# Linear-attention convolution block, causal attention, then an absmax-scaled feed-forward network

A Trainium2 kernel in raw Bass, and a series of changes to it. Each change is traced through the code, then its result is given.

The kernel runs three blocks over 32 images: `conv_block`, `causal_attention` over 192 heads, and `project_and_ffn` over groups of six entries. In the first two, each engine runs its own software pipeline through `_pipeline`, in which `on(s)` selects the item that is s steps behind and many SBUF tiles have two or four slots. The attention block spreads the BF16 parts of queries and keys that `conv_block` packed, transposes them through the PSUM bank `turned`, subtracts a row maximum, and passes exponentials through the ring `PR` to `values`. Inside each block, semaphores that count finished items, units or tiles order the hand-overs between engines, and also the reuse of slots and PSUM banks.

## The inputs

The reference program's inputs, by name, type and shape:

~~~text
x: float32 [32, 96, 32, 32]
L0_conv_qkv_w: float32 [96, 288]
L0_conv_proj_w: float32 [96, 96]
L0_conv_proj_b: float32 [96]
L0_conv_ln_g: float32 [96]
L0_conv_ln_b: float32 [96]
L0_conv_fc1_w: float32 [96, 384]
L0_conv_fc1_b: float32 [384]
L0_conv_fc2_w: float32 [384, 96]
L0_conv_fc2_b: float32 [96]
L1_attn_Wk: float32 [96, 96]
L1_attn_Wq: float32 [96, 96]
L1_attn_Wv: float32 [96, 96]
L1_attn_Wp: float32 [96, 96]
L1_attn_bp: float32 [96]
L1_ffn_W1: float32 [384, 96]
L1_ffn_b1: float32 [384]
L1_ffn_W2: float32 [96, 384]
L1_ffn_b2: float32 [96]
~~~

## The kernel

This version passes the check below. Parts that the changes do not touch are left out, as marked.

~~~python
import concourse.bass as bass
from concourse import mybir
from contextlib import ExitStack
import math
FP32 = mybir.dt.float32
BF16 = mybir.dt.bfloat16
U32 = mybir.dt.uint32
ALU = mybir.AluOpType
ACT = mybir.ActivationFunctionType
AX = mybir.AxisListType
BATCH, C, SIDE = 32, 96, 32
L = SIDE * SIDE
P = 128
TILES = L // P
BANK = 512
HIDDEN = 4 * C
CHUNKS = HIDDEN // P
GN_CH = C // 32
LIN_HEADS, LIN_DIM = 8, C // 8
HEADS, HD = 6, C // 6
ROWS = L * C // HD
NHEADS = BATCH * HEADS
PW = 3 * HD // 2
PACK = PW + HD + PW
STACK = 6 * HD
GROUPS = 5
GB = BATCH // GROUPS
QB, QEPS = 128.0, 1e-5
NEG = -1.0e30
def _bcast(ap, axis, n):
    ap = ap.unsqueeze(axis)
    shape = list(ap.shape)
    shape[axis] = n
    return ap.broadcast_to(shape)
def _above(sem_wait, sem, value):
    if not isinstance(value, int) or value > 0:
        sem_wait(sem, value)
def _constants(nc, ctx):
    def sb(name, shape, dt=FP32):
        return ctx.enter_context(nc.sbuf_tensor(name, shape, dt))
# ... lines 41 to 63 left out
def prepare(nc, w, A):
    ctx = ExitStack()
    with ctx:
        def sb(name, shape, dt=FP32):
            return ctx.enter_context(nc.sbuf_tensor(name, shape, dt))
        def sem(name):
            return ctx.enter_context(nc.semaphore(name))
# ... lines 71 to 96 left out
        bank = [ctx.enter_context(nc.psum_tensor(f"prep{i}", [P, BANK], FP32)) for i in range(8)]
# ... lines 98 to 120 left out
        NLOADS = len(loads)
        MADE = 16
        with nc.Block() as block:
            @block.sync
            def _(sp):
                with nc.allow_non_contiguous_dma(reason="bias columns, once"):
                    for dst, src in loads:
                        sp.dma_start(dst, src).then_inc(loaded, 16)
                sp.wait_ge(loaded, 16 * NLOADS)
# ... lines 130 to 209 left out
            def _(pe):
                pe.wait_ge(step, 9)
                idn = w["ident"]
                pe.matmul(bank[0][0:C, 0:HIDDEN], w["centre"][:, :], g_fc1[:, :], start=True, stop=True)
                for k in range(CHUNKS):
                    pe.matmul(bank[1][:, k:k + 1], fc1_raw[:, k * P:(k + 1) * P], lnb[:, :], start=True, stop=True)
                pe.transpose(bank[2][0:C, 0:C], w["w_lin"][:, 0:C], idn[0:C, 0:C])
                for k in range(CHUNKS):
                    pe.transpose(bank[3][0:C, k * P:(k + 1) * P], fc2_raw[:, k, :], idn[:, :])
                pe.matmul(bank[4][0:C, 0:1], w["proj"][:, :], fc2b[:, :], start=True, stop=True)
                pe.matmul(bank[5][0:C, 0:4 * C], w["centre"][:, :], attn_raw[:, :], start=True, stop=True)
                for k in range(CHUNKS):
                    pe.transpose(bank[6][0:C, k * P:(k + 1) * P], w1_raw[:, k, :], idn[:, :])
                for k in range(CHUNKS):
                    mm = pe.transpose(bank[7][:, k * C:(k + 1) * C], w2_raw[:, k * P:(k + 1) * P], idn[0:C, 0:C])
                mm.then_inc(products, 1)
                pe.wait_ge(step, 20)
                for k in range(CHUNKS):
                    pe.matmul(bank[0][:, k * C:(k + 1) * C], fc2_t[:, k * P:(k + 1) * P], w["proj"][:, :],
                              start=True, stop=True)
                pe.matmul(bank[1][0:C, 0:GROUPS], ones1[:, 0:C], s1[:, :], start=True, stop=True)
                pe.matmul(bank[2][:, 0:GROUPS], ones2[:, :], sp2[:, :], start=True, stop=True).then_inc(products, 1)
def _pipeline(eng, body, items, stages, unroll):
    first = -(-(stages + 2) // unroll) * unroll
    count = (items - first) // unroll
    last = first + count * unroll
    def peeled(i):
        body(i, i % unroll, i // unroll, lambda s: 0 <= i - s < items)
    for i in range(first):
        peeled(i)
    with eng.Fori(0, count) as k:
        for r in range(unroll):
            body(k * unroll + (first + r), r, k + first // unroll, lambda s: True)
    for i in range(last, items + stages - 1):
        peeled(i)
def _dmas(lap, slot, back, slots):
    return (lap + ((slot - back) // slots + 1)) * 16
def conv_block(nc, w, x_in, x1, rows):
    with ExitStack() as ctx:
        def sb(name, shape, dt=FP32):
            return ctx.enter_context(nc.sbuf_tensor("cb_" + name, shape, dt))
        def sem(name):
            return ctx.enter_context(nc.semaphore("cb_" + name))
        X = sb("x", [C, 2, L])
        XR = sb("x_again", [C, 2, L])
        X1 = sb("x1", [C, 2, L])
        XS = sb("xs", [C, 2, L])
        STATS = sb("stats", [C, 2, 6])
        MV = sb("mean_var", [C, 4])
        GS = sb("group_stats", [C, 4])
        GV = sb("group_var", [C, 3])
        QKV = sb("qkv", [P, 2, TILES, 4 * C])
        SQ = sb("squares", [P, TILES, 3 * C])
        NS = sb("norm_sums", [P, TILES, 16])
        NR = sb("norm_roots", [P, 2, TILES, 16])
        VS = sb("var_sums", [P, TILES])
        VR = sb("var_roots", [P, TILES])
        KR = sb("k_scale", [P, TILES, 8])
        XRS = sb("x_scale", [P, TILES])
        KH = sb("k_hat", [P, 2, TILES, C])
        XN = sb("xn", [P, 2, TILES, C])
        QV = sb("q_norm_v", [P, 2, TILES, C])
        O = sb("o", [P, TILES, C])
        OSQ = sb("o_squares", [P, TILES, C])
        OS = sb("o_sums", [P, TILES * 8])
        OR = sb("o_roots", [P, TILES * 8])
        OI = sb("o_scale", [P, TILES * 8])
        OH = sb("o_hat", [P, TILES, C])
        AM = sb("attn_matrix", [C, C])
        MM = sb("query_matrix", [C, C])
        XNT = sb("xn_t", [C, L])
        OHT = sb("o_hat_t", [C, L])
        HT = sb("hidden_t", [P, 2, CHUNKS, L])
        AQKV = sb("a_qkv", [P, 2, TILES, 3 * C])
        ASQ = sb("a_squares", [P, TILES, C])
        AVS = sb("a_var_sums", [P, TILES])
        AVR = sb("a_var_roots", [P, TILES])
        ASC = sb("a_scale", [P, 2, TILES])
        AQK = sb("a_qk", [P, TILES * HEADS, 2, HD])
        AR1 = sb("a_rest", [P, TILES * HEADS, 2, HD])
        PK = sb("packed", [P, 2, TILES * HEADS, PACK], U32)
        def part(slot, n):
            return PK[:, slot, :, :].bitcast(BF16).rearrange("p r (m d) -> p r m d", d=HD)[:, :, n:n + 6:5, :]
        pq, pt, pf, po = (ctx.enter_context(nc.psum_tensor("cb_ps_" + n, [P, 2 * BANK], FP32))
                          for n in ("qkv", "turn", "hidden", "out"))
        KV, M_, G_ = po[0:C, 0:C], po[0:C, C:2 * C], po[0:C, 2 * C:2 * C + 3]
# ... lines 296 to 304 left out
        S = {n: sem(n) for n in names}
        def halves(ps):
            return ps[:, :].rearrange("p (a n) -> p a n", a=2)[:, :, 0:4 * C]
        with nc.Block() as block:
            @block.sync
            def _(sp):
                def body(i, r, lap, on):
                    if on(0):
                        _above(sp.wait_ge, S["xs_ready"], i - 1)
                        sp.dma_start(X[:, r, :], x_in[i]).then_inc(x_loaded[r], 16)
                    if on(3):
                        _above(sp.wait_ge, S["x1_ready"], i - 4)
                        sp.dma_start(XR[:, (r + 1) % 2, :], x_in[i - 3]).then_inc(xr_loaded[(r + 1) % 2], 16)
                    if on(4):
                        sp.wait_ge(S["x1_ready"], i - 3)
                        sp.dma_start(x1[i - 4], X1[:, r, :]).then_inc(x1_stored[r], 16)
                    if on(7):
                        sp.wait_ge(S["low_ready"], i - 6)
                        sp.dma_start(rows[i - 7].rearrange("(t p) n -> p t n", p=P),
                                     PK[:, (r + 1) % 2, :, :].rearrange("p (t j) n -> p t (j n)", j=HEADS)
                                     ).then_inc(rows_stored[(r + 1) % 2], 16)
                _pipeline(sp, body, BATCH, 8, 2)
                for r in range(2):
                    sp.wait_ge(x1_stored[r], 16 * (BATCH // 2))
                    sp.wait_ge(rows_stored[r], 16 * (BATCH // 2))
            @block.vector
            def _(dve):
                def body(i, r, lap, on):
# ... lines 333 to 379 left out
                    if on(1):
                        dve.wait_ge(S["squares"], 2 * i)
                        dve.tensor_reduce(VS[:, :], SQ[:, :, 2 * C:3 * C], AX.X, ALU.add)
                        dve.tensor_reduce(NS[:, :, :],
                                          SQ[:, :, 0:2 * C].rearrange("p t (h d) -> p t h d", d=LIN_DIM),
                                          AX.X, ALU.add).then_inc(S["norm_sums"], 1)
                        dve.wait_ge(S["norm_roots"], 2 * i)
                        dve.reciprocal(XRS[:, :], VR[:, :]).then_inc(S["norm_scales"], 1)
                        dve.reciprocal(KR[:, :, :], NR[:, q, :, 8:16]).then_inc(S["norm_scales"], 1)
                        dve.wait_ge(S["norm_scales"], 2 * i)
                        dve.tensor_tensor(XN[:, q, :, :], QKV[:, q, :, 3 * C:4 * C], _bcast(XRS[:, :], 2, C),
                                          ALU.mult).then_inc(S["xn_ready"], 1)
                        dve.tensor_tensor(KH[:, q, :, :].rearrange("p t (h d) -> p t h d", d=LIN_DIM),
                                          QKV[:, q, :, C:2 * C].rearrange("p t (h d) -> p t h d", d=LIN_DIM),
                                          _bcast(KR[:, :, :], 3, LIN_DIM), ALU.mult).then_inc(S["khat_ready"], 1)
                    if on(3):
                        dve.wait_ge(S["out_done"], i - 2)
                        dve.wait_ge(xr_loaded[q], _dmas(lap, r, 3, 2))
                        _above(dve.wait_ge, x1_stored[q], _dmas(lap, r, 5, 2))
                        _above(dve.wait_ge, S["a_psum"], TILES * (i - 4))
                        dve.scalar_tensor_tensor(out=X1[:, q, :], in0=po[0:C, :], scalar=w["out_bias"][:, 0:1],
                                                 in1=XR[:, q, :], op0=ALU.add, op1=ALU.add).then_inc(S["x1_ready"], 1)
                    if on(2):
                        dve.wait_ge(S["u_done"], i - 1)
                        dve.wait_ge(S["qv_ready"], i - 1)
                        _above(dve.wait_ge, S["ohat_ready"], i - 2)
                        dve.scalar_tensor_tensor(out=O[:, :, :].rearrange("p (a t) c -> p a (t c)", a=2),
                                                 in0=QV[:, r, :, :].rearrange("p (a t) c -> p a (t c)", a=2),
                                                 scalar=0.5, in1=halves(pf), op0=ALU.mult,
                                                 op1=ALU.add).then_inc(S["o_ready"], 1)
                    if on(0):
                        dve.wait_ge(S["gn_std"], i + 1)
                        dve.reciprocal(GV[:, 2:3], GV[:, 1:2]).then_inc(S["gn_scale"], 1)
                        dve.wait_ge(S["gn_scale"], i + 1)
                        _above(dve.wait_ge, S["u_done"], i - 1)
                        dve.tensor_scalar(XS[:, r, :], X[:, r, :], GS[:, 0:1], GV[:, 2:3], ALU.subtract,
                                          ALU.mult).then_inc(S["xs_ready"], 1)
                _pipeline(dve, body, BATCH, 7, 2)
            @block.gpsimd
            def _(pool):
                def body(i, r, lap, on):
                    q = (r + 1) % 2
                    if on(3):
                        pool.wait_ge(S["o_scale"], i - 2)
                        _above(pool.wait_ge, S["oht_psum"], i - 3)
                        pool.tensor_tensor(OH[:, :, :].rearrange("p t (h d) -> p (t h) d", d=LIN_DIM),
                                           O[:, :, :].rearrange("p t (h d) -> p (t h) d", d=LIN_DIM),
                                           _bcast(OI[:, :], 2, LIN_DIM), ALU.mult).then_inc(S["ohat_ready"], 1)
                    if on(5):
                        pool.wait_ge(S["a_scale"], i - 4)
                        _above(pool.wait_ge, rows_stored[q], _dmas(lap, r, 7, 2))
                        v = PK[:, q, :, PW:PW + HD].bitcast(FP32).rearrange("p (t j) d -> p t j d", j=HEADS)
                        pool.tensor_tensor(v, AQKV[:, q, :, 2 * C:3 * C].rearrange("p t (j d) -> p t j d", d=HD),
                                           _bcast(_bcast(ASC[:, q, :], 2, HEADS), 3, HD),
                                           ALU.mult).then_inc(S["v_ready"], 1)
                        pool.wait_ge(S["high_ready"], i - 4)
                        _above(pool.wait_ge, S["low_ready"], i - 5)
# ... lines 437 to 445 left out
            def _(act):
                def body(i, r, lap, on):
# ... lines 448 to 454 left out
                    if on(6):
                        act.wait_ge(S["rest_ready"], i - 5)
                        act.activation(part(r, 1), AR1[:, :, :, :], ACT.Copy).then_inc(S["mid_ready"], 1)
                    if on(5):
                        act.wait_ge(S["a_sums"], i - 4)
# ... lines 460 to 464 left out
                    if on(1):
                        for t in range(TILES):
                            act.wait_ge(S["qkv_psum"], 8 * (i - 1) + t + 1)
                            act.activation(QKV[:, q, t, :], pq[:, (t % 2) * BANK:(t % 2) * BANK + 4 * C],
                                           ACT.Copy).then_inc(S["qkv_copied"], 1)
                        act.wait_ge(S["qkv_copied"], 8 * i)
                        act.activation(SQ[:, :, 2 * C:3 * C], QKV[:, q, :, 3 * C:4 * C],
                                       ACT.Square).then_inc(S["squares"], 1)
                        act.activation(SQ[:, :, 0:2 * C], QKV[:, q, :, 0:2 * C], ACT.Square).then_inc(S["squares"], 1)
                    if on(3):
                        act.wait_ge(S["oht_psum"], i - 2)
                        act.activation(OHT[:, :], pt[0:C, :], ACT.Copy).then_inc(S["oht_ready"], 1)
                    if on(5):
                        act.wait_ge(S["qk_ready"], i - 4)
                        _above(act.wait_ge, rows_stored[q], _dmas(lap, r, 7, 2))
                        act.activation(part(q, 0), AQK[:, :, :, :], ACT.Copy).then_inc(S["high_ready"], 1)
                    if on(0):
                        act.wait_ge(S["gn_var"], i + 1)
                        act.activation(GV[:, 1:2], GV[:, 0:1], ACT.Sqrt, bias=w["eps"][0:C, 0:1],
                                       scale=-1.0).then_inc(S["gn_std"], 1)
# ... lines 485 to 489 left out
                    if on(2):
                        for k in range(CHUNKS):
                            for a in range(2):
                                act.wait_ge(S["fc1_psum"], 6 * (i - 2) + 2 * k + a + 1)
                                act.activation(HT[:, r, k, a * BANK:(a + 1) * BANK], pf[:, a * BANK:(a + 1) * BANK],
                                               ACT.Silu, bias=w["fc1_bias"][:, k:k + 1]).then_inc(S["hid_ready"], 1)
                    if on(4):
                        for t in range(TILES):
                            act.wait_ge(S["a_psum"], TILES * (i - 4) + t + 1)
                            if t == 0:
                                _above(act.wait_ge, S["v_ready"], i - 5)
                                _above(act.wait_ge, S["a_sums"], i - 4)
                            act.activation(AQKV[:, r, t, :], pq[:, (t % 2) * BANK:(t % 2) * BANK + 3 * C], ACT.Copy)
                            act.activation(ASQ[:, t, :], pq[:, (t % 2) * BANK + 3 * C:(t % 2) * BANK + 4 * C],
                                           ACT.Square).then_inc(S["a_copied"], 1)
                _pipeline(act, body, BATCH, 7, 2)
            @block.tensor
            def _(pe):
                def hidden(i, k):
                    for a in range(2):
                        if k:
                            pe.wait_ge(S["hid_ready"], 6 * (i - 2) + 2 * k + a - 1)
                        pe.matmul(pf[:, a * BANK:(a + 1) * BANK], w["fc1"][:, k * P:(k + 1) * P],
                                  XNT[:, a * BANK:(a + 1) * BANK], start=True, stop=True).then_inc(S["fc1_psum"], 1)
                def body(i, r, lap, on):
                    q = (r + 1) % 2
                    if on(2):
                        pe.wait_ge(S["xn_ready"], i - 1)
                        _above(pe.wait_ge, S["oht_ready"], i - 3)
                        for t in range(TILES):
                            mm = pe.transpose(pt[0:C, t * P:(t + 1) * P], XN[:, r, t, :], w["ident"][:, :])
                        mm.then_inc(S["xnt_psum"], 1)
                        pe.wait_ge(S["khat_ready"], i - 1)
                    if on(4):
                        pe.wait_ge(S["x1_ready"], i - 3)
                    if on(2):
                        for t in range(TILES):
# ... lines 527 to 533 left out
                    if on(1):
                        pe.wait_ge(S["xs_ready"], i)
                        for t in range(TILES):
# ... lines 537 to 542 left out
                            pe.matmul(pq[:, (t % 2) * BANK:(t % 2) * BANK + 4 * C], XS[:, q, t * P:(t + 1) * P],
                                      w["w_lin"][:, :], start=True, stop=True).then_inc(S["qkv_psum"], 1)
                    if on(0):
                        pe.wait_ge(S["g_copied"], i + 1)
                    if on(2):
                        pe.matmul(M_, w["wq_t"][:, :], AM[:, :], start=True, stop=True).then_inc(S["m_done"], 1)
                    if on(3):
                        pe.wait_ge(S["ohat_ready"], i - 2)
                        if on(2):
                            pe.wait_ge(S["xnt_ready"], i - 1)
                        for t in range(TILES):
                            mm = pe.transpose(pt[0:C, t * P:(t + 1) * P], OH[:, t, :], w["ident"][:, :])
                        mm.then_inc(S["oht_psum"], 1)
                    if on(2):
                        pe.wait_ge(S["xnt_ready"], i - 1)
                        _above(pe.wait_ge, S["o_ready"], i - 2)
                        hidden(i, 0)
                    if on(3):
                        if on(2):
                            pe.wait_ge(S["m_ready"], i - 1)
                        for a in range(2):
                            half = slice(a * BANK, (a + 1) * BANK)
                            for k in range(CHUNKS):
                                pe.matmul(po[0:C, half], w["fc2"][:, k, :], HT[:, q, k, half], start=(k == 0),
                                          stop=False)
                            if a == 0:
                                pe.wait_ge(S["oht_ready"], i - 2)
                            mm = pe.matmul(po[0:C, half], w["proj"][:, :], OHT[:, half], start=False, stop=True)
                        mm.then_inc(S["out_done"], 1)
                    if on(2):
                        hidden(i, 1)
                        hidden(i, 2)
                    if on(4):
                        for t in range(TILES):
                            if t >= 2:
# ... lines 578 to 581 left out
                                pe.wait_ge(S["a_copied"], 8 * (i - 5) + t + 7)
                            pe.matmul(pq[:, (t % 2) * BANK:(t % 2) * BANK + 4 * C], X1[:, r, t * P:(t + 1) * P],
                                      w["w_attn"][:, :], start=True, stop=True).then_inc(S["a_psum"], 1)
                    if on(2):
                        pe.wait_ge(S["m_ready"], i - 1)
                        pe.wait_ge(S["hid_ready"], 6 * (i - 1))
                        for t in range(TILES):
                            c0 = (t // 4) * BANK + (t % 4) * C
                            mm = pe.matmul(pf[:, c0:c0 + C], XS[:, r, t * P:(t + 1) * P], MM[:, :], start=True,
                                           stop=True)
                        mm.then_inc(S["u_done"], 1)
                _pipeline(pe, body, BATCH, 7, 2)
def _score_units():
    units = [[(0, 0, BANK, 0)], [(0, BANK, BANK, 0)]]
# ... lines 596 to 603 left out
def causal_attention(nc, w, rows, att):
    scale = C ** -0.5
    UNITS = _score_units()
    NU = len(UNITS)
    QUNITS = [(qb, k0, min(BANK, (qb + 1) * P - k0)) for qb in range(TILES)
              for k0 in range(0, (qb + 1) * P, BANK)]
    NQ = len(QUNITS)
    SLOTS = 4
    RING = 4
    QBANKS, KBANKS = 3, 3
    LAG = 2
    VW = 32
    QG = P // VW
    with ExitStack() as ctx:
        def sb(name, shape, dt=FP32):
            return ctx.enter_context(nc.sbuf_tensor("at_" + name, shape, dt))
        def pb(name, shape, dt=FP32):
            return ctx.enter_context(nc.psum_tensor("at_ps_" + name, shape, dt))
        def sem(name):
            return ctx.enter_context(nc.semaphore("at_" + name))
        ST = sb("stacks", [P, SLOTS, TILES, PW + PACK + PW], U32)
        V = sb("v", [P, SLOTS, TILES, VW])
        QT = sb("q_t", [P, SLOTS, L], BF16)
        KT = sb("k_t", [P, SLOTS, L], BF16)
        MX = sb("unit_max", [P, TILES, 2])
        NM = sb("neg_max", [P, TILES])
        MP = sb("max_parts", [P, TILES, 32], BF16)
        PR = sb("probs", [P, RING, BANK])
        RC = sb("recip", [P, TILES])
        ONE = sb("one", [P, 1, 1])
        OT = sb("out_t", [P, 2 * P])
        AT = sb("att", [P, SLOTS, TILES, HD])
        pq = pb("queries", [P, QBANKS, BANK])
        pk = pb("keys", [P, KBANKS, BANK])
        pv = pb("values", [P, BANK])
        bank = pb("turn", [P, BANK])
        turned = bank[:, :].bitcast(BF16)
        out_t = pv[:, 0:2 * P]
        out_ps = bank[:, 0:2 * P].rearrange("p (t d) -> p t d", d=VW)
        loaded = [sem(f"loaded{i}") for i in range(SLOTS)]
        stored = [sem(f"stored{i}") for i in range(SLOTS)]
        names = ("set_up zeros_set one_set max_set parts_set spread q_turned k_turned q_ready k_ready q_scores unit_max head_max "
                 "max_high max_parts max_turned max_ready k_scores probs values out_copied out_turned recip out_ready").split()
        S = {n: sem(n) for n in names}
        src = rows.rearrange("b l (j n) -> (b l j) n", n=PACK).rearrange("(h t p) n -> h p t n", t=TILES, p=P)
        dst = att.rearrange("b l (j d) -> (b l j) d", d=HD).rearrange("(h t p) d -> h p t d", t=TILES, p=P)
        def k_stack(slot):
            return ST[:, slot, :, 0:2 * PW].bitcast(BF16)
        def q_stack(slot):
            return ST[:, slot, :, 2 * PW + HD:4 * PW + HD].bitcast(BF16)
        with nc.Block() as block:
            @block.sync
            def _(sp):
                def body(i, r, lap, on):
                    if on(0):
                        _above(sp.wait_ge, S["k_turned"], i - SLOTS + 1)
                        _above(sp.wait_ge, S["spread"], i - SLOTS + 1)
                        sp.dma_start(ST[:, r, :, PW:PW + PACK], src[i]).then_inc(loaded[r], 16)
                    if on(5):
                        q = (r - 5) % SLOTS
                        sp.wait_ge(S["out_ready"], i - 4)
                        sp.dma_start(dst[i - 5], AT[:, q, :, :]).then_inc(stored[q], 16)
                _pipeline(sp, body, NHEADS, 6, SLOTS)
                for r in range(SLOTS):
                    sp.wait_ge(stored[r], 16 * (NHEADS // SLOTS))
            @block.gpsimd
            def _(pool):
                pool.memset(V[:, :, :, HD:VW], 0.0).then_inc(S["zeros_set"], 1)
                pool.wait_ge(S["zeros_set"], 1)
                pool.memset(V[:, :, :, HD:HD + 1], 1.0)
                pool.memset(ONE[:, :, :], 1.0).then_inc(S["one_set"], 1)
                pool.wait_ge(S["one_set"], 1)
                def body(i, r, lap, on):
                    if on(0):
                        pool.wait_ge(loaded[r], _dmas(lap, r, 0, SLOTS))
                        _above(pool.wait_ge, S["values"], NU * (i - SLOTS + 1))
                        v = ST[:, r, :, 2 * PW:2 * PW + HD].bitcast(FP32)
                        pool.tensor_tensor(V[:, r, :, 0:HD], v, ONE[:, :, :].broadcast_to([P, TILES, HD]), ALU.mult)
                        ks, qs = k_stack(r), q_stack(r)
                        pool.tensor_copy(ks[:, :, 0:2 * HD], ks[:, :, 3 * HD:5 * HD])
                        pool.tensor_copy(ks[:, :, 2 * HD:3 * HD], ks[:, :, 3 * HD:4 * HD])
                        pool.tensor_copy(qs[:, :, 3 * HD:4 * HD], qs[:, :, HD:2 * HD])
                        high = qs[:, :, 0:HD].rearrange("p t (m d) -> p t m d", m=1)
                        pool.tensor_copy(qs[:, :, 4 * HD:6 * HD].rearrange("p t (m d) -> p t m d", m=2),
                                         high.broadcast_to([P, TILES, 2, HD])).then_inc(S["spread"], 1)
                _pipeline(pool, body, NHEADS, 5, SLOTS)
            @block.tensor
            def _(pe):
                pe.wait_ge(S["set_up"], 2)
                def turn_q(i, r):
                    pe.wait_ge(S["spread"], i + 1)
                    _above(pe.wait_ge, S["max_ready"], i - 1)
                    for t in range(TILES):
                        mm = pe.transpose(turned[0:STACK, t * P:(t + 1) * P], q_stack(r)[:, t, :], w["ident_bf"][:, :])
                    mm.then_inc(S["q_turned"], 1)
                def turn_k(i, r, out_turned):
                    if out_turned:
                        pe.wait_ge(S["out_ready"], i - 2)
                    else:
                        pe.wait_ge(S["q_ready"], i + 1)
                    for t in range(TILES):
                        mm = pe.transpose(turned[0:STACK, t * P:(t + 1) * P], k_stack(r)[:, t, :], w["ident_bf"][:, :])
                    mm.then_inc(S["k_turned"], 1)
                def turn_max(h, last):
                    pe.wait_ge(S["max_parts"], h + 1)
                    if not last:
                        pe.wait_ge(S["k_ready"], h + 2)
                    else:
                        pe.wait_ge(S["out_ready"], h - 1)
                    for t in range(TILES):
                        mm = pe.transpose(turned[96:128, t * P:(t + 1) * P], MP[:, t, :], w["ident_bf"][:, :])
                    mm.then_inc(S["max_turned"], 1)
                def turn_out(h, q_turned, max_turned):
                    pe.wait_ge(S["out_copied"], h + 1)
                    if q_turned:
                        pe.wait_ge(S["q_ready"], h + 4)
                    elif max_turned:
                        pe.wait_ge(S["max_ready"], h + 2)
                    else:
                        pe.wait_ge(S["out_ready"], h)
                    for a in range(2):
                        mm = pe.transpose(bank[:, a * P:(a + 1) * P], OT[:, a * P:(a + 1) * P], w["ident"][:, :])
                    mm.then_inc(S["out_turned"], 1)
                def query_scores(h, slot, u):
                    qb, k0, n = QUNITS[u]
                    if u == 0:
                        pe.wait_ge(S["q_ready"], h + 1)
                        pe.wait_ge(S["k_ready"], h + 1)
                    _above(pe.wait_ge, S["unit_max"], NQ * h + u - QBANKS + 1)
                    diag = k0 + n == (qb + 1) * P
                    mm = pe.matmul(pq[:, u % QBANKS, 0:n], QT[0:STACK, slot, qb * P:(qb + 1) * P],
# ... lines 735 to 738 left out
                    mm.then_inc(S["q_scores"], 1)
                def key_scores(h, slot, u):
                    if u == 0:
                        pe.wait_ge(S["max_ready"], h + 1)
                    _above(pe.wait_ge, S["probs"], NU * h + u - KBANKS + 1)
                    for kb, q0, n, c0 in UNITS[u]:
                        diag = q0 == kb * P
# ... lines 746 to 751 left out
                def values(h, slot, u):
                    pe.wait_ge(S["probs"], NU * h + u + 1)
                    if u == 0:
                        _above(pe.wait_ge, S["out_copied"], h)
                    for kb, q0, n, c0 in UNITS[u]:
                        for b in range(n // P):
                            qb = q0 // P + b
                            row, col = VW * (qb % QG), P * (qb // QG)
                            mm = pe.matmul(out_t[row:row + VW, col:col + P], V[:, slot, kb, :],
                                           PR[:, (slot * NU + u) % RING, c0 + b * P:c0 + (b + 1) * P],
                                           start=(u == 0 and b < QG), stop=True, skip_group_check=True)
                    mm.then_inc(S["values"], 1)
                def body(i, r, lap, on):
                    nq = 0
                    for u in range(NU):
# ... lines 767 to 779 left out
                        if u == 3 and on(1):
                            turn_q(i - 1, (r - 1) % SLOTS)
                        if u == 5 and on(4):
                            turn_out(i - 4, on(1), on(3))
                        if u == 7 and on(1):
                            turn_k(i - 1, (r - 1) % SLOTS, on(4))
                _pipeline(pe, body, NHEADS, 5, SLOTS)
            @block.scalar
            def _(act):
                def body(i, r, lap, on):
                    q = (r - 1) % SLOTS
                    for u in range(NU):
                        back = 3 if u >= LAG else 4
                        if on(back):
                            v = (u - LAG) % NU
                            act.wait_ge(S["k_scores"], NU * (i - back) + v + 1)
                            _above(act.wait_ge, S["values"], NU * (i - back) + v - RING + 1)
                            slot_unit = (r - back) % SLOTS * NU + v
                            act.activation(PR[:, slot_unit % RING, :], pk[:, slot_unit % KBANKS, :], ACT.Exp,
                                           scale=scale).then_inc(S["probs"], 1)
                        if u == 3 and on(1):
                            act.wait_ge(S["q_turned"], i)
                            act.activation(QT[0:STACK, q, :], turned[0:STACK, :], ACT.Copy).then_inc(S["q_ready"], 1)
                        if u == 7 and on(1):
                            act.wait_ge(S["k_turned"], i)
                            act.activation(KT[0:STACK, q, :], turned[0:STACK, :], ACT.Copy).then_inc(S["k_ready"], 1)
                _pipeline(act, body, NHEADS, 5, SLOTS)
            @block.vector
            def _(dve):
                dve.memset(MX[:, :, :], -3.0e38).then_inc(S["max_set"], 1)
                dve.memset(MP[:, :, :], 0.0).then_inc(S["parts_set"], 1)
                dve.memset(KT[96:128, :, :], 0.0).then_inc(S["set_up"], 1)
                dve.wait_ge(S["set_up"], 1)
                dve.memset(KT[96:98, :, :], 1.0).then_inc(S["set_up"], 1)
                dve.wait_ge(S["max_set"], 1)
                dve.wait_ge(S["parts_set"], 1)
                def body(i, r, lap, on):
                    for u, (qb, k0, n) in enumerate(QUNITS):
                        if on(2):
                            dve.wait_ge(S["q_scores"], NQ * (i - 2) + u + 1)
                            dve.tensor_reduce(MX[:, qb, k0 // BANK:k0 // BANK + 1], pq[:, u % QBANKS, 0:n], AX.X,
                                              ALU.max).then_inc(S["unit_max"], 1)
                        if u == 1 and on(3):
                            dve.wait_ge(S["max_turned"], i - 2)
                            dve.tensor_copy(QT[96:128, (r - 3) % SLOTS, :], turned[96:128, :]
                                            ).then_inc(S["max_ready"], 1)
                        if u == 6 and on(4):
                            dve.wait_ge(S["values"], NU * (i - 3))
                            dve.tensor_copy(OT[:, :], out_t).then_inc(S["out_copied"], 1)
                        if u == 8 and on(4):
                            dve.wait_ge(S["out_turned"], i - 3)
                            dve.reciprocal(RC[:, :], out_ps[:, :, HD]).then_inc(S["recip"], 1)
                            dve.wait_ge(S["recip"], i - 3)
                            _above(dve.wait_ge, stored[r], _dmas(lap, r, 8, SLOTS))
                            dve.tensor_tensor(AT[:, r, :, :], out_ps[:, :, 0:HD], _bcast(RC[:, :], 2, HD),
                                              ALU.mult).then_inc(S["out_ready"], 1)
                    if on(2):
                        dve.wait_ge(S["unit_max"], NQ * (i - 1))
                        dve.tensor_reduce(NM[:, :], MX[:, :, :], AX.X, ALU.max, negate=True).then_inc(S["head_max"], 1)
                        dve.wait_ge(S["head_max"], i - 1)
                        _above(dve.wait_ge, S["max_turned"], i - 2)
                        dve.tensor_copy(MP[:, :, 0], NM[:, :]).then_inc(S["max_high"], 1)
                        dve.wait_ge(S["max_high"], i - 1)
                        dve.tensor_tensor(MP[:, :, 1], NM[:, :], MP[:, :, 0],
                                          ALU.subtract).then_inc(S["max_parts"], 1)
                _pipeline(dve, body, NHEADS, 5, SLOTS)
def project_and_ffn(nc, w, att, x1, y_out):
    LIMIT = QB - QEPS
    REST = BATCH - GROUPS * GB
    with ExitStack() as ctx:
        def sb(name, shape, dt=FP32):
            return ctx.enter_context(nc.sbuf_tensor("ff_" + name, shape, dt))
        def sem(name):
            return ctx.enter_context(nc.semaphore("ff_" + name))
        AR = sb("att_rows", [P, 2, TILES, C])
        X1 = sb("x1", [C, 2, L])
        AT = sb("att_t", [C, L])
        X2 = sb("x2", [C, GB, L])
        SQ = sb("squares", [P, TILES, C])
        VS = sb("var_sums", [P, TILES])
        VR = sb("var_roots", [P, TILES])
        SCALE = sb("scale", [P, TILES])
        XN = sb("xn", [P, 2, TILES, C])
        XNT = sb("xn_t", [C + 1, L])
        Y1 = sb("hidden", [P, GB, CHUNKS, L])
        Y2 = sb("ffn", [C, GB, L])
        OUT = sb("out", [C, 2, L])
        G1, G2 = sb("max1", [P, GB * CHUNKS]), sb("max2", [C, GB])
        ROW = sb("row_of_ones", [1, P])
        M1, M2 = sb("group_max1", [P, 4]), sb("group_max2", [C, 4])
        pt, py, pc, pf = (ctx.enter_context(nc.psum_tensor("ff_ps_" + n, [P, 2 * BANK], FP32))
# ... lines 871 to 878 left out
        S = {n: sem(n) for n in names}
# ... lines 880 to 884 left out
        def first(g):
            return isinstance(g, int) and g == 0
        with nc.Block() as block:
            @block.sync
            def _(sp):
                def load(j, entry):
                    sp.dma_start(AR[:, j % 2, :, :], att[entry].rearrange("(t p) c -> p t c", p=P)
                                 ).then_inc(a_loaded[j % 2], 16)
                    sp.dma_start(X1[:, j % 2, :], x1[entry]).then_inc(x_loaded[j % 2], 16)
                def body(g, n, size):
                    for j in range(GB):
                        if not first(g):
                            sp.wait_ge(S["out_ready"], n(j + 1) - GB)
                            sp.dma_start(y_out[n(j) - GB], OUT[:, j % 2, :]).then_inc(stored[j % 2], 16)
                        if size == GB:
                            sp.wait_ge(S["att_turned"], n(j + 1))
                            sp.wait_ge(S["x2_ready"], n(j + 1))
                            load(j, n(j + 2))
                    if size == REST:
                        for j in range(REST):
                            sp.wait_ge(S["x2_ready"], n(j + 1))
                            sp.dma_start(y_out[n(j)], X2[:, j, :]).then_inc(stored[j % 2], 16)
                load(0, 0)
                load(1, 1)
                groups(sp, body)
                for r in range(2):
                    sp.wait_ge(stored[r], 16 * (BATCH // 2))
# ... lines 912 to 916 left out
                    def hidden(j, k):
                        for a in range(2):
                            if k or j:
                                pe.wait_ge(S["y1_copied"], 6 * n(j) + 2 * k + a - 1)
                            pe.matmul(pf[:, a * BANK:(a + 1) * BANK], w["w1"][:, k * P:(k + 1) * P],
                                      XNT[:, a * BANK:(a + 1) * BANK], start=True, stop=True
                                      ).then_inc(S["y1_psum"], 1)
# ... lines 924 to 1027 left out
            def _(dve):
                dve.memset(ROW[:, :], 1.0).then_inc(S["ones_set"], 1)
                dve.memset(XNT[C:C + 1, :], 1.0).then_inc(S["ones_set"], 1)
                def group_scale(g, entry, peak, maxima, M, name, all_name, scale_name):
                    dve.wait_ge(S[peak], entry)
                    dve.tensor_reduce(M[:, 0:1], maxima[:, :], AX.X, ALU.max).then_inc(S[name], 1)
                    dve.wait_ge(S[all_name], 2 * g + 1)
                    dve.tensor_reduce(M[0:1, 1:2], pc[0:1, 0:M.shape[0]], AX.X, ALU.max).then_inc(S[name], 1)
                    dve.wait_ge(S[all_name], 2 * g + 2)
                    dve.tensor_scalar(M[:, 2:3], pc[0:M.shape[0], BANK:BANK + 1], QEPS, 1.0 / QB, ALU.add, ALU.mult
                                      ).then_inc(S[scale_name], 1)
                    dve.wait_ge(S[scale_name], 2 * g + 1)
                    dve.reciprocal(M[:, 3:4], M[:, 2:3]).then_inc(S[scale_name], 1)
                def body(g, n, size):
# ... lines 1042 to 1059 left out
                    for j in range(max(size + 2, GB)):
                        if not first(g) and j < GB:
                            output(j)
                        if full and 1 <= j <= size:
                            q = (j - 1) % 2
                            dve.wait_ge(S["squares"], n(j))
                            dve.tensor_reduce(VS[:, :], SQ[:, :, :], AX.X, ALU.add).then_inc(S["var_sums"], 1)
                            dve.wait_ge(S["var_roots"], n(j))
                            dve.reciprocal(SCALE[:, :], VR[:, :]).then_inc(S["scale"], 1)
# ... lines 1069 to 1073 left out
                            ins.then_inc(S["xn_ready"], 1)
                        if j < size:
                            dve.wait_ge(S["y_done"], n(j + 1))
                            if not first(g):
                                dve.wait_ge(S["out_ready"], n(j + 1) - GB)
                            dve.wait_ge(x_loaded[j % 2], (g * (GB // 2) + (j // 2 + 1)) * 16)
                            dve.scalar_tensor_tensor(out=X2[:, j, :], in0=py[0:C, :], scalar=w["bp"][:, 0:1],
                                                     in1=X1[:, j % 2, :], op0=ALU.add, op1=ALU.add
                                                     ).then_inc(S["x2_ready"], 1)
                        if full and j >= 2:
                            peak1(j - 2)
                    if not full:
                        return
                    if not first(g):
                        for r in range(2):
                            dve.wait_ge(stored[r], g * (16 * GB // 2))
                    group_scale(g, 3 * n(size), "y1_max", G1, M1, "max1", "all_max1", "scale1")
                    for j in range(size + 1):
                        if j < size:
                            for k in range(CHUNKS):
# ... lines 1094 to 1096 left out
                        if j:
                            dve.wait_ge(S["y2_ready"], n(j))
                            dve.tensor_reduce(G2[:, j - 1:j], Y2[:, j - 1, :], AX.X, ALU.max,
                                              apply_absolute_value=True).then_inc(S["y2_max"], 1)
                groups(dve, body)
def build(nc, A, out):
    x1 = nc.dram_tensor("x_after_conv", [BATCH, C, L], FP32, kind="Internal").ap()
    rows = nc.dram_tensor("qkv_rows", [BATCH, L, HEADS * PACK], U32, kind="Internal").ap()
    att = nc.dram_tensor("attention_rows", [BATCH, L, C], FP32, kind="Internal").ap()
# ... lines 1106 to 1113 left out
_INS = ['x', 'L0_conv_qkv_w', 'L0_conv_proj_w', 'L0_conv_proj_b', 'L0_conv_ln_g', 'L0_conv_ln_b',
        'L0_conv_fc1_w', 'L0_conv_fc1_b', 'L0_conv_fc2_w', 'L0_conv_fc2_b', 'L1_attn_Wk', 'L1_attn_Wq',
        'L1_attn_Wv', 'L1_attn_Wp', 'L1_attn_bp', 'L1_ffn_W1', 'L1_ffn_b1', 'L1_ffn_W2', 'L1_ffn_b2']
def kernel(**inputs):
# ... lines 1118 to 1123 left out
    for name in _INS:
        a = _np.ascontiguousarray(inputs[name])
        arrays[f"in_{name}_dram"] = a
        args[name] = nc.dram_tensor(f"in_{name}_dram", a.shape, _mybir.dt.from_np(a.dtype), kind="ExternalInput").ap()
    out = nc.dram_tensor("out_0_dram", (BATCH, C, SIDE, SIDE), _mybir.dt.from_np(_np.dtype("float32")),
# ... lines 1129 to 1133 left out
~~~

## The check

Each version is built for the chip and then run in the instruction-level simulator with its race detector on. The run must end, and the outputs must be finite and agree with the reference within bounds. A version can fail by a data race (a PSUM bank conflict among them), a semaphore race, a deadlock, NaN or inf, wrong values, a read of memory that it has not written, or a refusal by the build. The simulator fills memory that was never written with NaN and refuses most reads of bytes that still belong to an earlier tile.

## Change 1, to the kernel above

~~~diff
--- before.py
+++ after.py
@@ -609,8 +609,8 @@
               for k0 in range(0, (qb + 1) * P, BANK)]
     NQ = len(QUNITS)
     SLOTS = 4
-    RING = 4
-    QBANKS, KBANKS = 3, 3
+    RING = 3
+    QBANKS, KBANKS = 3, 2
     LAG = 2
     VW = 32
     QG = P // VW
@@ -636,10 +636,10 @@
         pq = pb("queries", [P, QBANKS, BANK])
         pk = pb("keys", [P, KBANKS, BANK])
         pv = pb("values", [P, BANK])
-        bank = pb("turn", [P, BANK])
-        turned = bank[:, :].bitcast(BF16)
+        turned = pb("turn", [P, L], BF16)
+        po = pb("out", [P, BANK])
         out_t = pv[:, 0:2 * P]
-        out_ps = bank[:, 0:2 * P].rearrange("p (t d) -> p t d", d=VW)
+        out_ps = po[:, 0:2 * P].rearrange("p (t d) -> p t d", d=VW)
         loaded = [sem(f"loaded{i}") for i in range(SLOTS)]
         stored = [sem(f"stored{i}") for i in range(SLOTS)]
         names = ("set_up zeros_set one_set max_set parts_set spread q_turned k_turned q_ready k_ready q_scores unit_max head_max "
@@ -696,11 +696,8 @@
                     for t in range(TILES):
                         mm = pe.transpose(turned[0:STACK, t * P:(t + 1) * P], q_stack(r)[:, t, :], w["ident_bf"][:, :])
                     mm.then_inc(S["q_turned"], 1)
-                def turn_k(i, r, out_turned):
-                    if out_turned:
-                        pe.wait_ge(S["out_ready"], i - 2)
-                    else:
-                        pe.wait_ge(S["q_ready"], i + 1)
+                def turn_k(i, r):
+                    pe.wait_ge(S["q_ready"], i + 1)
                     for t in range(TILES):
                         mm = pe.transpose(turned[0:STACK, t * P:(t + 1) * P], k_stack(r)[:, t, :], w["ident_bf"][:, :])
                     mm.then_inc(S["k_turned"], 1)
@@ -708,21 +705,14 @@
                     pe.wait_ge(S["max_parts"], h + 1)
                     if not last:
                         pe.wait_ge(S["k_ready"], h + 2)
-                    else:
-                        pe.wait_ge(S["out_ready"], h - 1)
                     for t in range(TILES):
                         mm = pe.transpose(turned[96:128, t * P:(t + 1) * P], MP[:, t, :], w["ident_bf"][:, :])
                     mm.then_inc(S["max_turned"], 1)
-                def turn_out(h, q_turned, max_turned):
+                def turn_out(h):
                     pe.wait_ge(S["out_copied"], h + 1)
-                    if q_turned:
-                        pe.wait_ge(S["q_ready"], h + 4)
-                    elif max_turned:
-                        pe.wait_ge(S["max_ready"], h + 2)
-                    else:
-                        pe.wait_ge(S["out_ready"], h)
+                    _above(pe.wait_ge, S["out_ready"], h)
                     for a in range(2):
-                        mm = pe.transpose(bank[:, a * P:(a + 1) * P], OT[:, a * P:(a + 1) * P], w["ident"][:, :])
+                        mm = pe.transpose(po[:, a * P:(a + 1) * P], OT[:, a * P:(a + 1) * P], w["ident"][:, :])
                     mm.then_inc(S["out_turned"], 1)
                 def query_scores(h, slot, u):
                     qb, k0, n = QUNITS[u]
@@ -758,7 +748,7 @@
                             qb = q0 // P + b
                             row, col = VW * (qb % QG), P * (qb // QG)
                             mm = pe.matmul(out_t[row:row + VW, col:col + P], V[:, slot, kb, :],
-                                           PR[:, (slot * NU + u) % RING, c0 + b * P:c0 + (b + 1) * P],
+                                           PR[:, u % RING, c0 + b * P:c0 + (b + 1) * P],
                                            start=(u == 0 and b < QG), stop=True, skip_group_check=True)
                     mm.then_inc(S["values"], 1)
                 def body(i, r, lap, on):
@@ -780,9 +770,9 @@
                         if u == 3 and on(1):
                             turn_q(i - 1, (r - 1) % SLOTS)
                         if u == 5 and on(4):
-                            turn_out(i - 4, on(1), on(3))
-                        if u == 7 and on(1):
-                            turn_k(i - 1, (r - 1) % SLOTS, on(4))
+                            turn_out(i - 4)
+                        if u == 6 and on(1):
+                            turn_k(i - 1, (r - 1) % SLOTS)
                 _pipeline(pe, body, NHEADS, 5, SLOTS)
             @block.scalar
             def _(act):
@@ -794,13 +784,12 @@
                             v = (u - LAG) % NU
                             act.wait_ge(S["k_scores"], NU * (i - back) + v + 1)
                             _above(act.wait_ge, S["values"], NU * (i - back) + v - RING + 1)
-                            slot_unit = (r - back) % SLOTS * NU + v
-                            act.activation(PR[:, slot_unit % RING, :], pk[:, slot_unit % KBANKS, :], ACT.Exp,
+                            act.activation(PR[:, v % RING, :], pk[:, ((r - back) % SLOTS * NU + v) % KBANKS, :], ACT.Exp,
                                            scale=scale).then_inc(S["probs"], 1)
                         if u == 3 and on(1):
                             act.wait_ge(S["q_turned"], i)
                             act.activation(QT[0:STACK, q, :], turned[0:STACK, :], ACT.Copy).then_inc(S["q_ready"], 1)
-                        if u == 7 and on(1):
+                        if u == 6 and on(1):
                             act.wait_ge(S["k_turned"], i)
                             act.activation(KT[0:STACK, q, :], turned[0:STACK, :], ACT.Copy).then_inc(S["k_ready"], 1)
                 _pipeline(act, body, NHEADS, 5, SLOTS)
@@ -826,7 +815,7 @@
                         if u == 6 and on(4):
                             dve.wait_ge(S["values"], NU * (i - 3))
                             dve.tensor_copy(OT[:, :], out_t).then_inc(S["out_copied"], 1)
-                        if u == 8 and on(4):
+                        if u == 9 and on(4):
                             dve.wait_ge(S["out_turned"], i - 3)
                             dve.reciprocal(RC[:, :], out_ps[:, :, HD]).then_inc(S["recip"], 1)
                             dve.wait_ge(S["recip"], i - 3)
~~~

The change cuts `RING` to 3 and `KBANKS` to 2, gives `turned` and the output transposes separate PSUM tensors, drops waits that served the shared bank, and shifts `turn_k` and the final scaling by a unit. Two things are to be checked: whether each `turned` reader finishes before the next transpose overwrites it, and whether `values` and `act` agree on every `PR` slot across heads.

`turned` holds 1024 BF16 values per partition, one 2 KiB bank of its own, and output transposes go to `po`. `turn_k` of head h+1 waits for `q_ready` h+2, the scalar copy of that head's queries. `turn_max` of head h waits for `k_ready` h+2, the copy of head h+1's keys. `turn_q` of head h+2 waits for `max_ready` h+1, the vector copy of head h's maxima. Each reader is therefore counted before the next writer. At the ends, `query_scores` of head 0 has waited for `k_ready` 1 before `turn_q` of head 1, and `max_parts` of the last head follows `max_ready` of the head before it on the vector engine. In `po`, `turn_out` waits for `out_ready` h, which follows the last read of head h-1.

The causal triangle has 36 blocks of 128 by 128, four to a 512-column unit, so `NU` is 9. `act` writes `PR[:, v % RING, :]` and `values` reads slot `u % RING` of the same unit number, so they name one slot. Because 9 is a multiple of 3, units 6, 7 and 8 of a head are the previous occupants for units 0, 1 and 2 of the next. They lie three places back in the stream, and `NU * (i - back) + v - RING + 1` counts through that place.

Verdict: it passes the check.

Result: the version passed the check.

## Change 2, on top of change 1

~~~diff
--- before.py
+++ after.py
@@ -613,6 +613,7 @@
     QBANKS, KBANKS = 3, 2
     LAG = 2
     VW = 32
+    Q_COPIES, K_COPIES = (3, 4), (6, 7)
     QG = P // VW
     with ExitStack() as ctx:
         def sb(name, shape, dt=FP32):
@@ -786,12 +787,14 @@
                             _above(act.wait_ge, S["values"], NU * (i - back) + v - RING + 1)
                             act.activation(PR[:, v % RING, :], pk[:, ((r - back) % SLOTS * NU + v) % KBANKS, :], ACT.Exp,
                                            scale=scale).then_inc(S["probs"], 1)
-                        if u == 3 and on(1):
+                        if u in Q_COPIES and on(1):
+                            half = slice(Q_COPIES.index(u) * BANK, (Q_COPIES.index(u) + 1) * BANK)
                             act.wait_ge(S["q_turned"], i)
-                            act.activation(QT[0:STACK, q, :], turned[0:STACK, :], ACT.Copy).then_inc(S["q_ready"], 1)
-                        if u == 6 and on(1):
+                            act.activation(QT[0:STACK, q, half], turned[0:STACK, half], ACT.Copy).then_inc(S["q_ready"], 1)
+                        if u in K_COPIES and on(1):
+                            half = slice(K_COPIES.index(u) * BANK, (K_COPIES.index(u) + 1) * BANK)
                             act.wait_ge(S["k_turned"], i)
-                            act.activation(KT[0:STACK, q, :], turned[0:STACK, :], ACT.Copy).then_inc(S["k_ready"], 1)
+                            act.activation(KT[0:STACK, q, half], turned[0:STACK, half], ACT.Copy).then_inc(S["k_ready"], 1)
                 _pipeline(act, body, NHEADS, 5, SLOTS)
             @block.vector
             def _(dve):
~~~

The change splits each scalar-engine copy from `turned` into `QT` and `KT` into two halves issued at successive units, each incrementing `q_ready` or `k_ready`. Two things are to be checked: whether `query_scores` starts only after both halves of its head's `QT` and `KT` are written, and whether `turn_k` and `turn_max` overwrite `turned` only after both halves have been read.

The scalar engine now raises `q_ready` twice per head, at units 3 and 4, and `k_ready` twice, at units 6 and 7. `query_scores` still waits for `h + 1` of each. Head 1 asks for 2, which head 0 alone supplies, so its scores can start before its `QT` and `KT` exist. That is one fault, but `query_scores` of head 0 needs a `k_ready`, which needs `turn_k` of head 0 first.

`turn_k(0)` waits for `q_ready` 1. The copy of columns 0 to 511 raises it to 1; the copy of columns 512 to 1023, at unit 4, raises it to 2. The wait is met while the second copy may still be reading `turned[0:STACK, half]`. All 1024 BF16 columns lie in one 2 KiB bank, so the first transpose, into columns 0 to 127 of partitions 0 to 95, meets that read in the same bank and quadrants. The Trainium skill's PSUM page states that hardware does not arbitrate such a pair, whichever columns are touched. Nothing orders the two, so the access races.

Verdict: it fails with a data race.

Result: the version failed with a data race.

~~~text
PsumBankConflict: PSUM bank conflict (core 0): PE WRITE(at_ps_turn) and the earlier Activation READ(at_ps_turn) both use PSUM bank 6, partitions 0-31, and nothing orders them: the earlier instruction is Activation instruction #1346 and engine PE is only synchronized with Activation instructions through #1345. Two engines may not access one 2048-byte PSUM bank within the same 32-partition quadrant at the same time, reads included and whether or not their bytes overlap (here partitions 0-95 on Activation and 0-95 on PE): the bank is one single-ported RAM per partition and the hardware does not arbitrate. On trn2 the NEFF runs to completion and NRT reports TRAINIUM_NC_ERROR_TYPE_PSUM_COLLISION (NRT_EXEC_COMPLETED_WITH_ERR, code 1004), a colliding read can return corrupted data and a colliding Activation or DVE write is mostly dropped; measured for every pairing of a PE write, an Activation read or write and a DVE read or write in one block, clean across quadrants and across banks. Order the two with a semaphore wait, or put them on different banks. (neuron-cc's scheduler fences such pairs, in a pass concourse does not run; Tile serializes the accesses to each PSUM bank.)
[cut]
~~~

## Change 3, on top of change 1

~~~diff
--- before.py
+++ after.py
@@ -1063,8 +1063,6 @@
                             ins.then_inc(S["xn_ready"], 1)
                         if j < size:
                             dve.wait_ge(S["y_done"], n(j + 1))
-                            if not first(g):
-                                dve.wait_ge(S["out_ready"], n(j + 1) - GB)
                             dve.wait_ge(x_loaded[j % 2], (g * (GB // 2) + (j // 2 + 1)) * 16)
                             dve.scalar_tensor_tensor(out=X2[:, j, :], in0=py[0:C, :], scalar=w["bp"][:, 0:1],
                                                      in1=X1[:, j % 2, :], op0=ALU.add, op1=ALU.add
~~~

The change removes the vector engine's wait on `out_ready` before it writes `X2[:, j, :]` in groups after the first. Two things are to be checked: whether the previous group's `output(j)` has finished with `X2[:, j, :]` before the new write, and whether the remaining waits on `y_done` and `x_loaded` order that write after every other access to the same slot.

`GB` is 6, so a group keeps its entries in `X2[:, 0, :]` to `X2[:, 5, :]`, and the next group refills the same slots. `output(j)`, called in iteration j of that next group, forms the earlier entry's `OUT` from its residual in slot j, and `out_ready` counts it. Further down the same iteration `dve.scalar_tensor_tensor(out=X2[:, j, :], ...)` overwrites the slot. In group 1 with j = 0, the removed line asked for `out_ready` 7 - 6 = 1, the finish of `output(0)`.

Two waits remain. `y_done` says that `py` holds the projection. `x_loaded` says that `X1` has landed; entry 6 was fetched by `load(4, n(6))` in group 0, where `first(g)` skips the wait for `out_ready`. Neither carries the finish of `output(0)`.

The read and the write share the vector queue, but the check takes no order from that. The VectorE page's drain diagram has an op's last input consumed before the next op issues, but the page adds that a next op that is not held starts earlier; the check's rule is broken by this unsynchronised write after read.

Verdict: it fails with a data race.

Result: the version failed with a data race.

~~~text
RaceCondition: Single-core race (core 0)
WRITE(ff_x2) without proper synchronization with prior op READ(ff_x2) which is DVE instruction #4559, but this WRITE is only synchronized with DVE instructions through #4558.
Prior Instruction I-8594 : DVE TensorScalarPtr wait:S[ff_limited]>=R[DVE_tmp_8591] out=[dt.float32@ff_out_set:[[2048, 96], [1, 1024]]] in=[dt.float32@ff_ffn_set:[[6144, 96], [1, 1024]], -127.99999, dt.float32@ff_x2_set:[[6144, 96], [1, 1024]]] op0=AluOpType.max reverse0=False op1=AluOpType.add reverse1=False apply_transpose=False is_tensor_scalar_addr=False is_scalar_tensor_tensor=True is_tensor_tensor_scan=False negate_second_output=False  update:S[ff_out_ready]++1
[cut]
~~~

## Change 4, on top of change 1

~~~diff
--- before.py
+++ after.py
@@ -1063,8 +1063,6 @@
                             ins.then_inc(S["xn_ready"], 1)
                         if j < size:
                             dve.wait_ge(S["y_done"], n(j + 1))
-                            if not first(g):
-                                dve.wait_ge(S["out_ready"], n(j + 1) - GB)
                             dve.wait_ge(x_loaded[j % 2], (g * (GB // 2) + (j // 2 + 1)) * 16)
                             dve.scalar_tensor_tensor(out=X2[:, j, :], in0=py[0:C, :], scalar=w["bp"][:, 0:1],
                                                      in1=X1[:, j % 2, :], op0=ALU.add, op1=ALU.add
@@ -1073,10 +1071,7 @@
                             peak1(j - 2)
                     if not full:
                         return
-                    if not first(g):
-                        for r in range(2):
-                            dve.wait_ge(stored[r], g * (16 * GB // 2))
-                    group_scale(g, 3 * n(size), "y1_max", G1, M1, "max1", "all_max1", "scale1")
+                    group_scale(g, n(size), "y1_max", G1, M1, "max1", "all_max1", "scale1")
                     for j in range(size + 1):
                         if j < size:
                             for k in range(CHUNKS):
@@ -1087,6 +1082,17 @@
                             dve.wait_ge(S["y2_ready"], n(j))
                             dve.tensor_reduce(G2[:, j - 1:j], Y2[:, j - 1, :], AX.X, ALU.max,
                                               apply_absolute_value=True).then_inc(S["y2_max"], 1)
+                    group_scale(g, n(size), "y2_max", G2, M2, "max2", "all_max2", "scale2")
+                    dve.wait_ge(S["scale2"], 2 * g + 2)
+                    for j in range(size):
+                        dve.tensor_scalar(Y2[:, j, :], Y2[:, j, :], M2[:, 3:4], LIMIT, ALU.mult, ALU.min
+                                          ).then_inc(S["limited"], 1)
+                        dve.wait_ge(S["limited"], n(j + 1))
+                        if j >= 2:
+                            dve.wait_ge(stored[j % 2], (g * (GB // 2) + j // 2) * 16)
+                        dve.scalar_tensor_tensor(out=OUT[:, j % 2, :], in0=Y2[:, j, :], scalar=-LIMIT,
+                                                 in1=X2[:, j, :], op0=ALU.max, op1=ALU.add
+                                                 ).then_inc(S["out_ready"], 1)
                 groups(dve, body)
 def build(nc, A, out):
     x1 = nc.dram_tensor("x_after_conv", [BATCH, C, L], FP32, kind="Internal").ap()
~~~

The change adds the second scale, the limiting and the `OUT` writes to each full group's end on the vector engine, lowers the `y1_max` threshold, and removes the `out_ready` and earlier `stored` waits. Two things are to be checked: whether `sync` can issue the stores that the new `stored` waits count, and whether `n(size)` on `y1_max` covers every maximum in `G1`.

`sync` stores nothing in group 0, because `first(g)` skips that branch. In group 1, iteration 0 stores entry 0 and then waits for `x2_ready` 7; only iteration 1 stores entry 1. The new loop at the end of group 0 reaches j = 3 and waits for `stored[1]` at (0 + 1) * 16 = 16, the store of entry 1. `x2_ready` 7 needs the vector engine to enter group 1, and it is held in group 0. That circle is a deadlock, but it lies later in the vector stream than the second place.

`G1` has `GB * CHUNKS` = 18 columns, three per entry, and the removed call waited for `3 * n(size)` = 18. The new call waits for `y1_max` 6 in group 0, then `dve.tensor_reduce(M[:, 0:1], maxima[:, :], ...)` reads all 18. The last maxima come from `peak1(4)` and `peak1(5)` at j = 6 and 7, columns 12 to 17, right ahead of the call. The VectorE page states that the drain does not make a same-engine read after write safe. Those columns are read unordered, which is a race.

Verdict: it fails with a data race.

Result: the version failed with a data race.

~~~text
RaceCondition: Single-core race (core 0)
READ(ff_max1) without proper synchronization with prior op WRITE(ff_max1) which is DVE instruction #4520, but this READ is only synchronized with DVE instructions through #4519.
Prior Instruction I-8497 : DVE TensorReduce wait:S[ff_y1_copied]>=26 out=[dt.float32@ff_max1_set+12:[[18, 128], [1, 1]]] in=[dt.float32@ff_hidden_set+12288:[[18432, 128], [1, 1024]]] op=AluOpType.max axis=AxisListType.X apply_absolute_value=True  update:S[ff_y1_max]++1
Current Instruction I-8509 : DVE TensorReduce wait:S[ff_y1_max]>=6 out=[dt.float32@ff_group_max1_set:[[4, 128], [1, 1]]] in=[dt.float32@ff_max1_set:[[18, 128], [1, 18]]] op=AluOpType.max axis=AxisListType.X  update:S[ff_max1]++1
~~~

## Change 5, on top of change 1

~~~diff
--- before.py
+++ after.py
@@ -392,13 +392,6 @@
                         dve.tensor_tensor(KH[:, q, :, :].rearrange("p t (h d) -> p t h d", d=LIN_DIM),
                                           QKV[:, q, :, C:2 * C].rearrange("p t (h d) -> p t h d", d=LIN_DIM),
                                           _bcast(KR[:, :, :], 3, LIN_DIM), ALU.mult).then_inc(S["khat_ready"], 1)
-                    if on(3):
-                        dve.wait_ge(S["out_done"], i - 2)
-                        dve.wait_ge(xr_loaded[q], _dmas(lap, r, 3, 2))
-                        _above(dve.wait_ge, x1_stored[q], _dmas(lap, r, 5, 2))
-                        _above(dve.wait_ge, S["a_psum"], TILES * (i - 4))
-                        dve.scalar_tensor_tensor(out=X1[:, q, :], in0=po[0:C, :], scalar=w["out_bias"][:, 0:1],
-                                                 in1=XR[:, q, :], op0=ALU.add, op1=ALU.add).then_inc(S["x1_ready"], 1)
                     if on(2):
                         dve.wait_ge(S["u_done"], i - 1)
                         dve.wait_ge(S["qv_ready"], i - 1)
@@ -414,6 +407,13 @@
                         _above(dve.wait_ge, S["u_done"], i - 1)
                         dve.tensor_scalar(XS[:, r, :], X[:, r, :], GS[:, 0:1], GV[:, 2:3], ALU.subtract,
                                           ALU.mult).then_inc(S["xs_ready"], 1)
+                    if on(3):
+                        dve.wait_ge(S["out_done"], i - 2)
+                        dve.wait_ge(xr_loaded[q], _dmas(lap, r, 3, 2))
+                        _above(dve.wait_ge, x1_stored[q], _dmas(lap, r, 5, 2))
+                        _above(dve.wait_ge, S["a_psum"], TILES * (i - 4))
+                        dve.scalar_tensor_tensor(out=X1[:, q, :], in0=po[0:C, :], scalar=w["out_bias"][:, 0:1],
+                                                 in1=XR[:, q, :], op0=ALU.add, op1=ALU.add).then_inc(S["x1_ready"], 1)
                 _pipeline(dve, body, BATCH, 7, 2)
             @block.gpsimd
             def _(pool):
@@ -613,6 +613,7 @@
     QBANKS, KBANKS = 3, 2
     LAG = 2
     VW = 32
+    Q_COPIES, K_COPIES = (3, 4), (6, 7)
     QG = P // VW
     with ExitStack() as ctx:
         def sb(name, shape, dt=FP32):
@@ -697,14 +698,14 @@
                         mm = pe.transpose(turned[0:STACK, t * P:(t + 1) * P], q_stack(r)[:, t, :], w["ident_bf"][:, :])
                     mm.then_inc(S["q_turned"], 1)
                 def turn_k(i, r):
-                    pe.wait_ge(S["q_ready"], i + 1)
+                    pe.wait_ge(S["q_ready"], 2 * i + 2)
                     for t in range(TILES):
                         mm = pe.transpose(turned[0:STACK, t * P:(t + 1) * P], k_stack(r)[:, t, :], w["ident_bf"][:, :])
                     mm.then_inc(S["k_turned"], 1)
                 def turn_max(h, last):
                     pe.wait_ge(S["max_parts"], h + 1)
                     if not last:
-                        pe.wait_ge(S["k_ready"], h + 2)
+                        pe.wait_ge(S["k_ready"], 2 * h + 4)
                     for t in range(TILES):
                         mm = pe.transpose(turned[96:128, t * P:(t + 1) * P], MP[:, t, :], w["ident_bf"][:, :])
                     mm.then_inc(S["max_turned"], 1)
@@ -717,8 +718,8 @@
                 def query_scores(h, slot, u):
                     qb, k0, n = QUNITS[u]
                     if u == 0:
-                        pe.wait_ge(S["q_ready"], h + 1)
-                        pe.wait_ge(S["k_ready"], h + 1)
+                        pe.wait_ge(S["q_ready"], 2 * h + 2)
+                        pe.wait_ge(S["k_ready"], 2 * h + 2)
                     _above(pe.wait_ge, S["unit_max"], NQ * h + u - QBANKS + 1)
                     diag = k0 + n == (qb + 1) * P
                     mm = pe.matmul(pq[:, u % QBANKS, 0:n], QT[0:STACK, slot, qb * P:(qb + 1) * P],
@@ -786,12 +787,14 @@
                             _above(act.wait_ge, S["values"], NU * (i - back) + v - RING + 1)
                             act.activation(PR[:, v % RING, :], pk[:, ((r - back) % SLOTS * NU + v) % KBANKS, :], ACT.Exp,
                                            scale=scale).then_inc(S["probs"], 1)
-                        if u == 3 and on(1):
+                        if u in Q_COPIES and on(1):
+                            half = slice(Q_COPIES.index(u) * BANK, (Q_COPIES.index(u) + 1) * BANK)
                             act.wait_ge(S["q_turned"], i)
-                            act.activation(QT[0:STACK, q, :], turned[0:STACK, :], ACT.Copy).then_inc(S["q_ready"], 1)
-                        if u == 6 and on(1):
+                            act.activation(QT[0:STACK, q, half], turned[0:STACK, half], ACT.Copy).then_inc(S["q_ready"], 1)
+                        if u in K_COPIES and on(1):
+                            half = slice(K_COPIES.index(u) * BANK, (K_COPIES.index(u) + 1) * BANK)
                             act.wait_ge(S["k_turned"], i)
-                            act.activation(KT[0:STACK, q, :], turned[0:STACK, :], ACT.Copy).then_inc(S["k_ready"], 1)
+                            act.activation(KT[0:STACK, q, half], turned[0:STACK, half], ACT.Copy).then_inc(S["k_ready"], 1)
                 _pipeline(act, body, NHEADS, 5, SLOTS)
             @block.vector
             def _(dve):
~~~

The change moves the vector engine's `X1` update to the end of its body, splits the copies into `QT` and `KT` into halves, and doubles the `q_ready` and `k_ready` thresholds. Two things are to be checked: whether the waits now ahead of `x1_ready` can be met without it, and whether every `q_ready` and `k_ready` wait covers both halves of its head.

Step i of the vector engine now reaches `x1_ready` i-2 after `u_done` i-1 and `gn_std` i+1. `gn_std` belongs to item i and comes from a scalar block waiting for `gn_var`. `u_done` i-1 ends the tensor engine's step i. Ahead of it stands `x1_ready` i-3, item i-4, which the vector engine raised in step i-1 after `out_done` i-3, a count of tensor step i-1. The `a_psum` matmuls read that same item, and `sync` loads `XR` on `x1_ready` i-4. All ask for earlier counts. `po` is read later in step i, but tensor step i+1 waits for `x1_ready` i-2 before its `on(2)` matmuls after `khat_ready`.

Each head raises `q_ready` at units 3 and 4 and `k_ready` at units 6 and 7, so after head h each stands at 2h+2. `query_scores` waits for 2h+2 of both. `turn_k` of head i waits for 2i+2, both query halves. `turn_max` of head h waits for 2h+4, both key halves of head h+1, and `turn_q` of head h+2 follows through `max_ready` h+1. No threshold falls between two halves.

Verdict: it passes the check.

Result: the version passed the check.
